# A change to a kernel

A Trainium2 kernel in Tile. Each change is traced through the code before it is run; then its result is given, and at the end why.

## The inputs

From the reference program:

~~~python
kernel_name = 'mk_gnn_ffn_d1_gnn_r8_0ffe34'
~~~

The reference program's inputs, by name, type and shape:

~~~text
x: float32 [6250, 256]
src: int32 [100000]
dst: int32 [100000]
L0_gnn_W: float32 [256, 256]
L0_gnn_att_src: float32 [8, 32]
L0_gnn_att_dst: float32 [8, 32]
L0_gnn_bias: float32 [256]
L0_gnn_ln_scale: float32 [256]
L0_gnn_ln_bias: float32 [256]
L0_ffn_W_gat: float32 [256, 16]
L0_ffn_att_src: float32 [4, 4]
L0_ffn_att_dst: float32 [4, 4]
L0_ffn_b_gat: float32 [16]
L0_ffn_ln_gamma: float32 [16]
L0_ffn_ln_beta: float32 [16]
L0_ffn_W1: float32 [4, 256, 512]
L0_ffn_b1: float32 [4, 512]
L0_ffn_W2: float32 [4, 512, 256]
L0_ffn_b2: float32 [4, 256]
L0_ffn_edge_index: int32 [2, 131072]
~~~

## The kernel

This version passes the check below. Parts that the changes do not touch are left out, as marked.

~~~python
import math
from contextlib import ExitStack
import concourse.bass as bass
import concourse.tile as tile
from concourse import mybir
from concourse._compat import with_exitstack
from concourse.masks import make_identity
F32 = mybir.dt.float32
F16 = mybir.dt.float16
BF = mybir.dt.bfloat16
I32 = mybir.dt.int32
I16 = mybir.dt.int16
AF = mybir.ActivationFunctionType
OP = mybir.AluOpType
AX = mybir.AxisListType
P = 128
N = 6250
NT = 49
D = 256
BIG = 1.0e30
OOB = 1048576.0
EPS = 1e-5
WS = 256.0
TB = 7
HOLD = 44
ZP = 3
KP = 35
KM = 2
KT = 1
BT = 3, 8, 12, 13, 13
NS = 20
YA = 4
XD = 0
XB = 7
YG = 5
SB = 3
NB = 4
NBB = 3
YBB = 5
LE = 3
SF = 16
LP = 6
LB = 0
PST = 1
GP = 7
ZLAG = 2
FAR = 64
S0 = 80
SG = 20
RG = 30
EG = 2, 0
EF = 1, 0
def raw(t, off, ap):
    return bass.AP(tensor=t.tensor, offset=t.offset + off, ap=ap)
def ioff(ap):
    return bass.IndirectOffsetOnAxis(ap=ap, axis=0)
class Phase:
    def __init__(self, name, nch, heads, ch, ends, cut=None, split=False):
# ... lines 59 to 67 left out
        self.split = split
        self.cut = nch if cut is None else cut
        self.groups, self.tiles = [], []
        for lo, hi in ((0, self.cut), (self.cut, nch)):
            c0 = lo
            while c0 < hi:
                n = self.g if hi - c0 > ends[0] * self.g else self.g // 2 if hi - c0 > ends[1] * self.g else self.g // 4
                n = min(n - c0 % n, hi - c0)
                self.groups.append((c0, n))
                c0 += n
            n = ((hi - lo - 1) % 127 + 32) // 32 * 32 - 1 if hi - lo > 127 else hi - lo
            while lo < hi:
                self.tiles.append((lo, min(n, hi - lo)))
                lo += n
                n = 127
        self.q7 = len(self.tiles)
        self.nm = sum(c0 < self.cut for c0, _ in self.tiles)
class K:
    def __init__(self, ctx, tc, a, out):
        self.ctx, self.tc, self.nc, self.a, self.out = ctx, tc, tc.nc, a, out
        self.const = ctx.enter_context(tc.tile_pool(name="const", bufs=1))
        self.dram = ctx.enter_context(tc.tile_pool(name="dram", bufs=1, space=bass.MemoryType.DRAM))
        self.misc = ctx.enter_context(tc.tile_pool(name="misc", bufs=3, space=bass.MemoryType.PSUM))
    def ps(self, name="m"):
        return self.misc.tile([P, 512], F32, tag="misc", name=name)
    def constants(self):
        nc, c = self.nc, self.const
        nc.scalar.preload_act_table_set("natural_log_exp_and_others")
        self.ident = c.tile([P, P], F32, name="ident")
        make_identity(nc, self.ident)
        self.iota = c.tile([P, P], F32, name="iota")
        nc.gpsimd.iota(self.iota, pattern=[[1, P]], base=0, channel_multiplier=0,
                       allow_small_or_imprecise_dtypes=True)
        self.iota_b = c.tile([P, P], BF, name="iota_b")
        nc.vector.tensor_copy(self.iota_b, self.iota)
        self.diff = diff = self.ec.tile([P, P], F32, name="diff")
        nc.gpsimd.iota(diff, pattern=[[1, P]], base=0, channel_multiplier=-1,
                       allow_small_or_imprecise_dtypes=True)
        self.sd = self.ec.tile([P, 2, P], BF, name="sd")
        self.su = self.ec.tile([P, 2, P], F32, name="su")
        for t, i, v in ((self.sd, 0, 1), (self.sd, 1, 1 - P), (self.su, 0, -1), (self.su, 1, P - 1)):
            nc.vector.tensor_scalar(t[:, i, :], diff, float(v), None, op0=OP.is_equal)
        self.node = c.tile([P, 2, NT], F32, name="node")
        nc.gpsimd.iota(self.node, pattern=[[FAR * P, 2], [P, NT]], base=0, channel_multiplier=1,
                       allow_small_or_imprecise_dtypes=True)
        self.iota16 = self.ec.tile([P, SB * P], I16, name="iota16")
        nc.gpsimd.iota(self.iota16, pattern=[[1, SB * P]], base=0, channel_multiplier=0)
        self.crow = self.ec.tile([8, P], F32, name="crows")
        nc.gpsimd.iota(self.crow, pattern=[[P, P]], base=-P, channel_multiplier=P * P,
                       allow_small_or_imprecise_dtypes=True)
        self.plus = c.tile([P, 1], F32, name="plus1")
        nc.vector.memset(self.plus, 1.0)
        self.none = c.tile([P, 1], F32, name="minus1")
        nc.vector.memset(self.none, -1.0)
    def expander(self, ph, tmp):
        nc = self.nc
        w = P * ph.h
        t = tmp.tile([P, P, ph.h], F32, tag="S0", name=f"expf{ph.n}")
        nc.gpsimd.iota(t, pattern=[[1, P], [0, ph.h]], base=0, channel_multiplier=-1,
                       allow_small_or_imprecise_dtypes=True)
        ph.exp = ph.pool.tile([P, w], BF, name=f"exp{ph.n}")
        nc.vector.tensor_scalar(ph.exp, t.rearrange("p a b -> p (a b)"), 0.0, None, op0=OP.is_equal)
    def structure(self, ph, dstf, srcf, tmp):
        nc, c, q = self.nc, self.const, ph.q
        n = ph.n
        if ph.split:
            ph.start = self.starts_matmul(ph, dstf, tmp)
        else:
            ph.start = self.starts_gather(ph, dstf, tmp)
        iota_q = self.iota[:, None, :].to_broadcast([P, q, P])
        iss = tmp.tile([P, q, P], F32, tag="S5", name=f"iss{n}")
        nc.vector.tensor_tensor(iss[:, :, 1:], dstf[:, :, 1:], dstf[:, :, : P - 1], op=OP.not_equal)
        nc.vector.memset(iss[:, :, 0:1], 1.0)
        ph.pen = ph.pool.tile([P, q, P + 1], BF, name=f"pen{n}")
# ... lines 142 to 144 left out
        seg = tmp.tile([P, q, P], F32, tag="S1", name=f"seg{n}")
        for i in range(q):
            nc.vector.tensor_tensor_scan(seg[:, i, :], iss[:, i, :], iss[:, i, :], 0.0, OP.max, OP.max)
        if ph.split:
            ph.segT = ph.pool.tile([P, q * P], BF, name=f"segT{n}")
        ph.srcT = ph.pool.tile([P, q * P], I32, name=f"srcT{n}")
        for src, dst in ((srcf, ph.srcT),) + (((seg, ph.segT),) if ph.split else ()):
            for i0 in range(0, q, 4):
                m = min(4, q - i0)
                pt = self.psr.tile([P, 512], F32, tag="srt", name="trn")
# ... lines 155 to 158 left out
        cols = tmp.tile([P, 3, q], F32, tag="cols", name=f"cols{n}")
# ... lines 160 to 162 left out
        ph.hidx = ph.pool.tile([P, q], I32, name=f"hidx{n}")
        nc.vector.tensor_scalar(ph.hidx, dstf[:, :, 0], float(N - 1), None, op0=OP.min)
        st, pn = ph.start(0)
        ph.ne = c.tile([P, NT], F32, name=f"ne{n}")
        nc.vector.tensor_tensor(ph.ne, pn[:, :NT], st[:, :NT], op=OP.is_gt)
        ph.aidx = c.tile([P, NT], I32, name=f"aidx{n}")
        nc.vector.tensor_tensor(ph.aidx, st[:, :NT], ph.ne, op=OP.mult)
        ph.used = c.tile([P, 1], I32, name=f"used{n}")
        nc.vector.tensor_copy(ph.used, st[:, NT - 1:NT])
        nc.vector.scalar_tensor_tensor(st[:, :NT], ph.ne, -OOB, st[:, :NT], op0=OP.mult, op1=OP.add)
        ph.zidx = ph.pool.tile([P, NT], I32, name=f"zidx{n}")
        nc.vector.tensor_scalar(ph.zidx, st[:, :NT], OOB, None, op0=OP.add)
        if ph.split:
            st, pn = ph.start(1)
            ph.mult = c.tile([P, NT], F32, name=f"mult{n}")
# ... lines 178 to 180 left out
    def squares(self, ph, tmp):
        nc, q, n = self.nc, ph.q, ph.n
        ph.SQ = self.dram.tile([5, q * P * P], BF, name=f"SQ{n}")
        def parts(x, hi, lo, m, tag):
            i = tmp.tile(m, I32, tag=tag[0], name="sqi")
            j = tmp.tile(m, I32, tag=tag[1], name="sqj")
            nc.vector.tensor_tensor(i, x, x, op=OP.mult)
            nc.vector.tensor_single_scalar(j, i, P - 1, op=OP.bitwise_and)
            nc.scalar.copy(lo, j)
            nc.vector.tensor_single_scalar(i, i, 16383 - (P - 1), op=OP.bitwise_and)
            nc.scalar.copy(hi, i)
        rq = [tmp.tile([P, q, P], BF, tag=t, name=f"rq{n}") for t in ("S0", "S2", "S5", "efsrc")]
# ... lines 193 to 197 left out
        row = tmp.tile([1, 5, P], BF, tag="cnt", name=f"sqr{n}")
# ... lines 199 to 201 left out
        rd = self.dram.tile([5, P], BF, name=f"sqd{n}")
        nc.sync.dma_start(rd.rearrange("(o s) e -> o s e", o=1), row)
        ph.sqr = ph.pool.tile([5, P], BF, name=f"sqc{n}")
        nc.sync.dma_start(ph.sqr, rd)
    def starts_matmul(self, ph, dstf, tmp):
        nc, q, n = self.nc, ph.q, ph.n
        hl = tmp.tile([P, q, 2, P], BF, tag="S2", name=f"hl{n}")
        di = tmp.tile([P, q, P], I32, tag="S3", name=f"di{n}")
        d2 = tmp.tile([P, q, P], I32, tag="S4", name=f"dj{n}")
# ... lines 211 to 215 left out
        rd = tmp.tile([P, q, 2, P + 1], BF, tag="S0", name=f"rd{n}")
        nc.vector.memset(rd[:, :, 0, 0:1], 1.0)
        nc.vector.memset(rd[:, :, 1, 0:1], 0.0)
        for i in range(q):
            pr = self.psr.tile([P, 512], F32, tag="srt", name="prev")
# ... lines 221 to 228 left out
    def starts_gather(self, ph, dstf, tmp):
        nc, q, n = self.nc, ph.q, ph.n
        rows = self.dram.tile([q * P, P], F32, name=f"dst{n}")
        nc.sync.dma_start(rows.rearrange("(q p) e -> p q e", p=P), dstf)
        hi = tmp.tile([P, 2, q], I32, tag="c7", name=f"hi{n}")
        hb = tmp.tile([P, 2, q], BF, name=f"hb{n}")
# ... lines 235 to 238 left out
        ol = tmp.tile([P, q, P], BF, tag="S2", name=f"ol{n}")
        oh = tmp.tile([P, q, NT], BF, tag="S4", name=f"oh{n}")
# ... lines 241 to 243 left out
        ph_ = self.pst.tile([P, 512], F32, tag="pst", name="hist")
        for i in range(q):
            nc.tensor.matmul(ph_[:, :NT], lhsT=ol[:, i, :], rhs=oh[:, i, :], start=(i == 0), stop=(i == q - 1))
        hs = tmp.tile([P, 2, NT], F32, tag="none", name=f"hs{n}")
        nc.vector.tensor_copy(hs[:, 0, :], ph_[:, :NT])
        up = tmp.tile([P, 2, P], F32, tag="S0", name=f"up{n}")
        nc.vector.memset(up[:, 0, :], 1.0)
        nc.vector.tensor_scalar(up[:, 1, :], self.diff, 0.0, None, op0=OP.is_gt)
        pc = self.pst.tile([P, 512], F32, tag="pst", name="smaller")
        for j in range(2):
            nc.tensor.matmul(pc[:, j * NT:(j + 1) * NT], lhsT=up[:, j, :], rhs=hs[:, 0, :], start=True, stop=True)
        ct = tmp.tile([P, 2, NT], F32, tag="less", name=f"ct{n}")
# ... lines 256 to 260 left out
        ci = tmp.tile([P, NT], I32, tag="zh", name=f"ci{n}")
        nc.vector.tensor_copy(ci, ct[:, 1, :])
        st = tmp.tile([P, NT + 1], F32, tag="st", name=f"st{n}")
        nc.vector.memset(st[:, NT:], 0.0)
        cnt = tmp.tile([P, NT], F32, tag="cnt", name=f"cnt{n}")
        for k in range(NT):
            r = tmp.tile([P, P], F32, tag="ind", name="crows", bufs=16)
# ... lines 268 to 273 left out
    def successors(self, st):
        nc = self.nc
        pn = self.psr.tile([P, 512], F32, tag="srt", name="next")
        nc.tensor.matmul(pn[:, :NT], lhsT=self.su[:, 0, :], rhs=st[:, :NT], start=True, stop=False)
        nc.tensor.matmul(pn[:, :NT], lhsT=self.su[:, 1, :], rhs=st[:, 1:], start=False, stop=True)
        return pn
    def starts(self, ph, half, rd, dstf, tmp):
        nc, q, n = self.nc, ph.q, f"{ph.n}{half}"
        st = tmp.tile([P, NT + 1], F32, tag="st", name=f"st{n}")
        nc.vector.memset(st[:, NT:], 0.0)
        cnt = tmp.tile([P, NT], F32, tag="cnt", name=f"cnt{n}")
        for k0 in range(0, NT, SB):
            m = min(SB, NT - k0)
            ind = [tmp.tile([P, SB * P], BF, tag="ind", name=f"ind{n}", bufs=16) for _ in range(q)]
# ... lines 288 to 290 left out
            pr = (self.psr.tile([P, 512], F32, tag="srt", name="rows") if k0 // SB % 2 else
                  self.pst.tile([P, 512], F32, tag="pst", name="rows"))
# ... lines 293 to 298 left out
            for j in range(m):
                less = tmp.tile([P, P], F32, tag="less", name="less")
# ... lines 301 to 307 left out
    def chains(self, ph, cols, tmp):
        nc, c, q, n = self.nc, self.const, ph.q, ph.n
        L = q * P
        W = L + 4
        hd = self.dram.tile([3, W], F32, name=f"hd{n}")
        for i in range(3):
            nc.sync.dma_start(raw(hd, i * W + 2, [[1, P], [P, q]]), cols[:, i, :])
        padding = tmp.tile([1, 3, 2], F32, tag="padding", name=f"padding{n}")
# ... lines 316 to 319 left out
        h3 = tmp.tile([q, 3, P], F32, tag="S2", name=f"h3{n}")
        l3 = tmp.tile([q, 3, P], F32, tag="S3", name=f"l3{n}")
        sl = tmp.tile([q, 2, P], F32, tag="S4", name=f"sl{n}")
# ... lines 323 to 334 left out
        crow = tmp.tile([q, P], F32, tag="S5", name=f"crow{n}")
# ... lines 336 to 340 left out
        sd = self.dram.tile([q, 2, P], F32, name=f"sd{n}")
        nc.sync.dma_start(sd, sl)
        srow = [tmp.tile([1, L], F32, tag=f"S{i}", name=f"srow{i}{n}") for i in range(2)]
# ... lines 344 to 347 left out
        LP = ph.tiles[-1][0] + P + 1
        WP = max(LP, L) + 1
        hvd = self.dram.tile([3, WP], F32, name=f"hvd{n}")
# ... lines 351 to 353 left out
        none = tmp.tile([1, 3, WP - L], F32, tag="none", name=f"none{n}")
# ... lines 355 to 359 left out
        c7 = tmp.tile([P, 3, ph.q7], F32, tag="c7", name=f"c7{n}")
        hrow = tmp.tile([P, ph.q7, P], F32, tag="S0", name=f"hrow{n}")
        runs = []
        for i, (c0, _) in enumerate(ph.tiles):
            if runs and c0 == ph.tiles[i - 1][0] + 127:
                runs[-1][1] += 1
            else:
                runs.append([i, 1])
        for lo, m in runs:
            o = ph.tiles[lo][0]
# ... lines 370 to 382 left out
        ph.gidx = ph.pool.tile([P, ph.q7], I32, name=f"gidx{n}")
        ph.sidx = ph.pool.tile([P, ph.q7], I32, name=f"sidx{n}")
        nc.vector.tensor_copy(ph.gidx, c7[:, 1, :])
        nc.vector.tensor_copy(ph.sidx, c7[:, 2, :])
        hvr = tmp.tile([P, ph.q7], F32, tag="hvr", name=f"hvr{n}")
        nc.vector.scalar_tensor_tensor(hvr, c7[:, 0, :], 0.0, c7[:, 0, :], op0=OP.is_ge, op1=OP.add)
        nc.vector.tensor_scalar(hvr, hvr, 1.0, None, op0=OP.subtract)
        ph.L = ph.pool.tile([P, ph.q7, P], F32, name=f"L{n}")
        nc.vector.tensor_tensor(ph.L, hrow, hvr[:, :, None].to_broadcast([P, ph.q7, P]), op=OP.is_equal)
        ph.pc = ph.pool.tile([ph.h, ph.q7, P + 1], BF, name=f"pc{n}")
# ... lines 393 to 398 left out
    def zinit(self, ph, tmp):
        nc = self.nc
        rows = ph.nch * P
        ph.Z = self.dram.tile([rows, ph.h], F32, name=f"Z{ph.n}")
        ph.Zh = self.dram.tile([ph.q * P, ph.h], F32, name=f"Zh{ph.n}")
        ph.P = self.dram.tile([rows, ph.w2], F32, name=f"P{ph.n}")
        tot = rows * ph.h // P
        big = tmp.tile([P, 512], F32, tag="S4", name="bigneg")
# ... lines 407 to 411 left out
    def pinit(self, ph, tmp, anchors):
        nc = self.nc
        zc = tmp.tile([P, 512], F32, name="zeros")
        nc.vector.memset(zc, 0.0)
        tot = (ph.nch - ph.cut) * ph.w2
        zp = ph.P[ph.cut * P:, :].rearrange("(p a) w -> p (a w)", p=P)
        for i, o in enumerate(range(0, tot, 512)):
            m = min(512, tot - o)
            with self.tc.issue_after(anchors[i % len(anchors)][1]):
                nc.scalar.dma_start(zp[:, o:o + m], zc[:, :m])
    def zfill(self, ph, adst, ks, before):
        nc = self.nc
        for k in ks:
            s = nc.gpsimd.indirect_dma_start(
                out=ph.Z[:, :], out_offset=ioff(ph.zidx[:, k:k + 1]), in_=adst[:, k, :],
                in_offset=None, bounds_check=ph.nch * P - 1, oob_is_err=False)
            for o in before:
                self.tc.declare_no_dep(s.ins, o.ins, reason="rows of other nodes")
            before.append(s)
    def zheads(self, ph, adtab, tmp):
        nc = self.nc
        zh = tmp.tile([P, ph.q, ph.h], F32, tag="zh", name=f"zh{ph.n}")
        for i in range(ph.q):
            nc.gpsimd.indirect_dma_start(
                out=zh[:, i, :], out_offset=None, in_=adtab[:, :], in_offset=ioff(ph.hidx[:, i:i + 1]),
                bounds_check=N - 1, oob_is_err=False)
        nc.sync.dma_start(ph.Zh.rearrange("(q p) h -> p q h", p=P), zh)
    def group(self, ph, gi, table, gp, wp):
        nc, H, C, F = self.nc, ph.h, ph.c, ph.f
        c0, n = ph.groups[gi]
        R = n * H
        qi, cc = c0 // P, c0 % P
        hg = ph.g // 2
        ga = [gp.tile([P, hg, ph.w2], F32, tag="ga", name="ga") for _ in range(0, n, hg)]
        parts = [(x, i * hg, min(n - i * hg, hg)) for i, x in enumerate(ga)]
        for i in range(n):
            pool = nc.gpsimd.indirect_dma_start(
                out=ga[i // hg][:, i % hg, :ph.w1], out_offset=None, in_=table[:, :],
                in_offset=ioff(ph.srcT[:, c0 + i:c0 + i + 1]), bounds_check=N - 1, oob_is_err=False)
        zl = wp.tile([P, ph.g, H], F32, tag="zl", name="zl")
        nc.sync.dma_start(zl[1:, :n, :], ph.Z.rearrange("(c e) h -> e c h", e=P)[1:, c0:c0 + n, :])
        nc.sync.dma_start(zl[0:1, :n, :], ph.Zh.rearrange("(o c) h -> o c h", o=1)[:, c0:c0 + n, :])
        asr = wp.tile([P, ph.g, H], F32, tag="asr", name="asr")
# ... lines 455 to 457 left out
        if not ph.split:
            sq = wp.tile([5, ph.g * P], BF, tag="sq", name="sq")
# ... lines 460 to 466 left out
        pe = wp.tile([P, P + 1], F32, tag="pe", name="pe")
        act = nc.scalar.copy(pe[:R], pen)
        t = wp.tile([P, 4, P], F32, tag="t", name="t")
# ... lines 470 to 477 left out
        wm = wp.tile([P, 2, P], F32, tag="wm", name="wm")
# ... lines 479 to 487 left out
    def group_sums(self, ph, state, wp, rp, sub, per_bank, banks=(), first=None):
        nc, H, C, F = self.nc, ph.h, ph.c, ph.f
        c0, n, ga, sq = state
        for s0 in range(0, n, sub):
# ... lines 492 to 497 left out
            if ph.split:
                gb = wp.tile([P, 3, sub, ph.w2], BF, tag="gb", name="gb", bufs=32 // sub)
# ... lines 500 to 504 left out
            M = wp.tile([P, sub, P], BF if ph.split else F32, tag="M", name="M", bufs=32 // sub if ph.split else 2)
# ... lines 506 to 509 left out
            else:
                pd = self.md.tile([P, sub, P], F32, tag="md", name="md")
# ... lines 512 to 515 left out
            ob = wp.tile([P, sub, ph.w2], F32, tag="ob", name="ob", bufs=32 // sub if ph.split else 2)
            for b0 in range(0, m, per_bank):
                mb = min(per_bank, m - b0)
                turn = b0 // per_bank % (2 + len(banks))
                if turn < 2:
                    po = rp.tile([P, 512], F32, tag="po", name="po")
                else:
                    po = banks[turn - 2][0].tile([P, 512], F32, tag=banks[turn - 2][1], name="po")
# ... lines 524 to 532 left out
    def carry_rows(self, ph, q, prev, cp, end=None):
# ... lines 534 to 536 left out
        r0 = cp.tile([P, ph.w2], F32, tag="r0", name="r0")
# ... lines 538 to 545 left out
    def carry(self, ph, q, r0, cp):
# ... lines 547 to 549 left out
        m0 = cp.tile([H, 3, P], F32, tag="m0", name="m0")
# ... lines 551 to 558 left out
        sc = cp.tile([P, 2, H], F32, tag="sc", name="sc")
# ... lines 560 to 563 left out
        g = cp.tile([P, ph.w2], F32, tag="g", name="g")
# ... lines 565 to 567 left out
    def carry_gather(self, ph, q, cp):
        nc = self.nc
        rows = sum(ph.tiles[q]) * P
        ag = cp.tile([P, ph.w2], F32, tag="ag", name="ag")
        nc.gpsimd.indirect_dma_start(
            out=ag, out_offset=None, in_=ph.P[:rows, :], in_offset=ioff(ph.gidx[:, q:q + 1]),
            bounds_check=rows - 1, oob_is_err=False)
        return ag
    def carry_add(self, ph, g, ag, cp):
        nc, H = self.nc, ph.h
        e = cp.tile([P, 3, H], F32, tag="e", name="e")
        nc.vector.tensor_tensor(e[:, 0, :], ag[:, ph.w1:], g[:, ph.w1:], op=OP.max)
        nc.vector.tensor_tensor(e[:, 1, :], ag[:, ph.w1:], e[:, 0, :], op=OP.subtract)
        nc.vector.tensor_tensor(e[:, 2, :], g[:, ph.w1:], e[:, 0, :], op=OP.subtract)
        nc.scalar.activation(e[:, 1:, :], e[:, 1:, :], AF.Exp)
        gs = cp.tile([P, ph.w2], F32, tag="gs", name="gs")
        self.scale_rows(ph, ag, e[:, 1, :])
        self.scale_rows(ph, g, e[:, 2, :], gs)
        nc.vector.tensor_tensor(ag[:, :ph.w1], ag[:, :ph.w1], gs[:, :ph.w1], op=OP.add)
        nc.vector.tensor_copy(ag[:, ph.w1:], e[:, 0, :])
    def carry_put(self, ph, q, ag):
        rows = sum(ph.tiles[q]) * P
        self.nc.gpsimd.indirect_dma_start(
            out=ph.P[:rows, :], out_offset=ioff(ph.sidx[:, q:q + 1]), in_=ag, in_offset=None,
            bounds_check=rows - 1, oob_is_err=False)
    def after(self, instructions):
        st = ExitStack()
        for i in instructions:
            st.enter_context(self.tc.issue_after(i))
        return st
# ... lines 598 to 607 left out
            def rest():
                with self.tc.If(ph.reach > ph.cut * P):
                    list(self.some(ph, table, gp, wp, rp, cp, sub, per_bank,
                                   range(ng, len(ph.groups)), range(nm, ph.q7), []))
# ... lines 612 to 647 left out
    def scale_rows(self, ph, x, s, out=None):
        nc, H, C, F = self.nc, ph.h, ph.c, ph.f
        out = x if out is None else out
        nc.vector.tensor_tensor(out[:, :F].rearrange("p (h c) -> p h c", h=H),
                                x[:, :F].rearrange("p (h c) -> p h c", h=H),
                                s[:, :, None].to_broadcast([P, H, C]), op=OP.mult)
        nc.vector.tensor_tensor(out[:, F:ph.w1], x[:, F:ph.w1], s, op=OP.mult)
    def rstd(self, out, var, tmp, tag, scale=1.0):
        nc = self.nc
        n = var.shape[-1]
        v = tmp.tile([P, 3, n], F32, tag=f"rs{tag}{n}", name="rs", bufs=2)
        x, y, t = (v[:, i, :n] for i in range(3))
        nc.vector.tensor_scalar(x, var, scale, EPS, op0=OP.mult, op1=OP.add)
        nc.scalar.activation(t, x, AF.Ln)
        nc.scalar.activation(y, t, AF.Exp, scale=-0.5)
        nc.vector.tensor_tensor(t, y, y, op=OP.mult)
        nc.vector.scalar_tensor_tensor(t, t, -0.5, x, op0=OP.mult, op1=OP.mult)
        nc.vector.scalar_tensor_tensor(out, t, 1.5, y, op0=OP.add, op1=OP.mult)
    def load_rows(self, eng, tile_, src, k0, m, cols):
        full = m if (k0 + m) * P <= N else m - 1
        if full:
            eng.dma_start(tile_[:, :full, :], src[k0 * P:(k0 + full) * P, :].rearrange("(k p) d -> p k d", p=P))
        if full < m:
            r = N - (k0 + full) * P
            eng.dma_start(tile_[:r, full, :], src[(k0 + full) * P:N, :])
    def store_rows(self, dst, tile_, k0, m, eng=None):
        eng = eng or self.nc.sync
        full = m if (k0 + m) * P <= N else m - 1
        if full:
            eng.dma_start(dst[k0 * P:(k0 + full) * P, :].rearrange("(k p) d -> p k d", p=P), tile_[:, :full, :])
        if full < m:
            r = N - (k0 + full) * P
            eng.dma_start(dst[(k0 + full) * P:N, :], tile_[:r, full, :])
    def phase0(self, ph, p0, rp):
        nc, a, c = self.nc, self.a, self.const
        H = 8
        wc = self.ec.tile([P, 2, D + 2 * H], F32, name="wc")
        nc.scalar.dma_start(wc[:, :, :D], a["L0_gnn_W"].rearrange("(k p) d -> p k d", p=P))
        att = p0.tile([P, 2, D], F32, name="att")
        for i, nm in enumerate(("L0_gnn_att_src", "L0_gnn_att_dst")):
            nc.scalar.dma_start(att[:, i, :], raw(a[nm], 0, [[0, P], [1, D]]))
        wa = p0.tile([P, 2, D], F32, name="wa")
# ... lines 690 to 693 left out
        self.T1 = self.dram.tile([N, D + H], F32, name="T1")
        self.AD1 = self.dram.tile([N, H], F32, name="AD1")
        self.ad1 = self.ec.tile([P, NT, H], F32, name="ad1")
        self.mv = self.ec.tile([P, NT, 2], F32, name="mv")
        self.rs = self.ec.tile([P, NT], F32, name="rs0")
        self.nmr = self.ec.tile([P, NT], F32, name="nmr")
        self.XN = self.dram.tile([NT * P, D], F32, name="XN")
# ... lines 701 to 703 left out
    def phase0_rows(self, b, p0, rp, wc):
        nc, a, H = self.nc, self.a, 8
        k0 = b * TB
        x = p0.tile([P, TB, D], F32, tag="x", name="x", bufs=2)
# ... lines 708 to 710 left out
        st = p0.tile([P, TB, 6], F32, tag="st6", name="st6", bufs=2)
# ... lines 712 to 718 left out
        for i0 in range(0, TB, 2):
            m = min(2, TB - i0)
            pt = self.ps("xT")
            xn = p0.tile([P, 2, D], F32, tag="xn", name="xn", bufs=3)
# ... lines 723 to 731 left out
            xT = p0.tile([P, 4, P], F32, tag="xnT", name="xnT", bufs=3)
            nc.scalar.copy(xT[:, :2 * m].rearrange("p a b -> p (a b)"), pt[:, :2 * m * P])
            for i in range(m):
                k = k0 + i0 + i
                po = rp.tile([P, 512], F32, tag="po", name="po")
# ... lines 737 to 739 left out
                t = p0.tile([P, D + 2 * H], F32, tag="t1", name="t1", bufs=4)
# ... lines 741 to 744 left out
    def bcast(self, name, m, pool=None):
        t = (pool or self.const).tile([P, m], F32, name=f"bc_{name}")
        self.nc.scalar.dma_start(t, raw(self.a[name], 0, [[0, P], [1, m]]))
        return t
    def residuals(self, p, anchors):
        nc, a = self.nc, self.a
        lb = self.bcast("L0_gnn_ln_bias", D, self.ec)
        g = p.tile([1, D], F32, tag="rx", name="gbias")
        gs = p.tile([1, 3, D], BF, tag="ro", name="gparts")
# ... lines 754 to 759 left out
        self.GB = self.dram.tile([3, D], BF, name="GB")
        nc.scalar.dma_start(self.GB.rearrange("(o s) d -> o s d", o=1), gs)
        self.XB = self.dram.tile([NT * P, D], F32, name="XB")
        for k in range(0, NT, 2):
            m = min(2, NT - k)
            with self.tc.issue_after(anchors[2 + k * RG // NT][0]):
                x = p.tile([P, 2, D], F32, tag="rx" if k % 4 else "ro", name="rx")
# ... lines 767 to 769 left out
                nc.vector.tensor_tensor(x[:, :m], x[:, :m], lb[:, None, :].to_broadcast([P, m, D]), op=OP.add)
                nc.sync.dma_start(self.XB[k * P:(k + m) * P, :].rearrange("(k p) d -> p k d", p=P), x[:, :m])
    def gnn_edges(self, ph, tmp):
        nc, a = self.nc, self.a
        out = []
        E = a["dst"].shape[0]
        full = E // P
        fq = full // P
        for nm, pad in (("dst", 8191), ("src", 0)):
            ti = tmp.tile([P, ph.q, P], I32, tag="S3" if nm == "dst" else "S1", name=f"ei{nm}")
# ... lines 780 to 787 left out
            tf = tmp.tile([P, ph.q, P], F32, tag=f"ef{nm}", name=f"ef{nm}")
            if nm == "src":
                nc.vector.tensor_scalar(tf, ti, float(N - 1), None, op0=OP.min)
            else:
                nc.vector.tensor_scalar(tf, ti, 8191.0, None, op0=OP.min)
            out.append(tf)
        return out
    def sort_edges(self, ph, tmp, sp, out, anchors):
        nc, a = self.nc, self.a
        ei = a["L0_ffn_edge_index"]
        T = 1024
        pi = sp.tile([P, 1], I32, name="pi")
        nc.gpsimd.iota(pi, pattern=[[0, 1]], base=0, channel_multiplier=1)
        bit = sp.tile([P, 8], I32, name="bit")
# ... lines 802 to 805 left out
        sgn = sp.tile([P, 9], F32, name="sgn")
        nc.vector.tensor_scalar(sgn[:, :8], bit, -2.0, 1.0, op0=OP.mult, op1=OP.add)
        chg = sp.tile([P, 8], F32, name="chg")
        nc.vector.tensor_copy(chg[:, 0:1], sgn[:, 0:1])
        nc.vector.tensor_tensor(chg[:, 1:8], sgn[:, 1:8], sgn[:, 0:7], op=OP.mult)
        def buf(nm):
            return sp.tile([P, T], F32, tag="key", name=nm, bufs=2)
        steps = [0]
        def step(x, j, flip=False):
            steps[0] += 1
            if steps[0] <= S0:
                with self.tc.issue_after(self.early):
                    return step_(x, j, flip)
            with self.tc.issue_after(anchors[1 + (steps[0] - S0) * SG // (153 - S0)][0]):
                return step_(x, j, flip)
        def step_(x, j, flip):
            y = buf("y")
            xv = x.rearrange("p (n w d) -> p n w d", w=2, d=j)
            yv = y.rearrange("p (n w d) -> p n w d", w=2, d=j)
            lo, hi, oh = xv[:, :, 0, :], xv[:, :, 1, :], yv[:, :, 1, :]
            if flip:
                hi, oh = hi[:, :, ::-1], oh[:, :, ::-1]
            nc.vector.tensor_tensor(yv[:, :, 0, :], lo, hi, op=OP.min)
            nc.vector.tensor_tensor(oh, lo, hi, op=OP.max)
            return y
        x = buf("x0")
        e2 = ei.rearrange("s (p t) -> s p t", p=P)
        for t in range(0, T, 512):
            k = x[:, t:t + 512].bitcast(I32)
            si = sp.tile([P, 512], I32, tag="rx", name="si")
            di = sp.tile([P, 512], I32, tag="ro", name="dii")
# ... lines 837 to 854 left out
        for s in range(1, 8):
            y = buf("ys")
            nc.vector.tensor_scalar(y, x, chg[:, s:s + 1], None, op0=OP.mult)
            x = self.flip_pt(y, buf, sp)
# ... lines 859 to 867 left out
        kd = self.dram.tile([P, T], F32, name="keys")
        nc.sync.dma_start(kd, x)
        kt = tmp.tile([P, ph.q, P], F32, tag="S0", name="kt")
        nc.sync.dma_start(kt, kd.rearrange("a t -> (a t)").rearrange("(q p e) -> p q e", p=P, e=P))
        ki = kt.bitcast(I32)
        kj = tmp.tile([P, ph.q, P], I32, tag="S1", name="kj")
        nc.vector.tensor_single_scalar(kj, ki, 13, op=OP.logical_shift_right)
        nc.vector.tensor_single_scalar(kj, kj, 16383, op=OP.bitwise_and)
        tf = tmp.tile([P, ph.q, P], F32, tag="efdst", name="sdst")
        nc.vector.tensor_copy(tf, kj)
        out.append(tf)
        kj2 = tmp.tile([P, ph.q, P], I32, tag="S2", name="kj2")
        nc.vector.tensor_single_scalar(kj2, ki, 8191, op=OP.bitwise_and)
        tf = tmp.tile([P, ph.q, P], F32, tag="efsrc", name="ssrc")
        nc.vector.tensor_copy(tf, kj2)
        out.append(tf)
    def flip_pt(self, x, buf, sp):
        nc = self.nc
        y = buf("yt")
        for h in range(2):
            pt = self.psr.tile([P, 512], F32, tag="srt", name="srt")
            for b in range(4):
                o = (h * 4 + b) * P
                nc.tensor.transpose(pt[:, b * P:(b + 1) * P], x[:, o:o + P], self.ident)
            nc.scalar.copy(y[:, h * 512:(h + 1) * 512], pt)
        return y
    def weights(self, wp, anchors):
        nc, a, c = self.nc, self.a, self.const
        self.wd = self.dram.tile([8, P, 2, 1024], F16, name="wd")
        self.b1 = c.tile([P, 4, 4], F32, name="b1")
        nc.scalar.dma_start(self.b1, a["L0_ffn_b1"].rearrange("e (f p) -> p e f", p=P))
        for e in range(4):
            for i, src, w in ((e, a["L0_ffn_W1"][e].rearrange("(k p) f -> p k f", p=P), 512),
                              (e + 4, a["L0_ffn_W2"][e].rearrange("(f p) d -> p f d", p=P), 256)):
                for h in range(2):
                    with self.tc.issue_after(anchors[8 + 3 * i + h][1]):
                        s = wp.tile([P, 512], F32, tag="wst", name="wst")
                        m = 512 // w
                        nc.scalar.dma_start(s.rearrange("p (k f) -> p k f", f=w), src[:, h * m:(h + 1) * m])
                        hl = wp.tile([P, 2, 512], F16, tag="whl", name="whl")
                        self.split(hl[:, 0], hl[:, 1], s)
                        nc.sync.dma_start(self.wd[i][:, :, h * 512:(h + 1) * 512], hl)
        H = 4
        wg = self.wg = c.tile([P, 2, 24], F32, name="wg")
        nc.scalar.dma_start(wg[:, :, :16], a["L0_ffn_W_gat"].rearrange("(k p) d -> p k d", p=P))
        t = wp.tile([P, 2, 16], F32, name="wgt")
        at = wp.tile([P, 2, 16], F32, name="wga")
# ... lines 915 to 920 left out
    def split(self, hi, lo, x):
        nc = self.nc
        nc.scalar.mul(hi, x, WS)
        nc.vector.scalar_tensor_tensor(lo, x, WS, hi, op0=OP.mult, op1=OP.subtract)
    def nodes1(self, ph, nx, np_, rp, pf, tp):
        nc, c = self.nc, self.const
        sc = self.bcast("L0_gnn_ln_scale", D, np_)
        self.Y = self.dram.tile([5, NT * P, D], F32, name="Y")
        self.xf = [self.slot([P, 2, 4, P], F32, "xf") for _ in range(-(-NT // 4))]
        self.w1, self.w2 = [], []
        for e in range(4):
            self.w1.append(self.slot([P, 2, 2, 512], F16, "w1", e == 3))
            self.w2.append(self.slot([P, 2, 4, 256], F16, "w2", e == 3))
        self.T2 = self.dram.tile([N, 20], F32, name="T2")
        self.AD2 = self.dram.tile([N, 4], F32, name="AD2")
        self.t2 = c.tile([P, NT, 24], F32, name="t2")
        one = np_.tile([3, P], BF, name="one")
        nc.vector.memset(one, 1.0)
        gb = np_.tile([3, D], BF, name="gb")
        nc.scalar.dma_start(gb, self.GB)
        before, done = [], []
        for b, k0 in enumerate(range(0, NT, NB)):
            nb = min(NB, NT - k0)
            A = np_.tile([P, NB, ph.w1], F32, tag="A", name="A", bufs=NBB)[:, :nb, :]
            for i in range(nb):
                self.gather_a(ph, A[:, i, :], k0 + i)
            done.append(range(k0, k0 + nb))
            rc = np_.tile([P, NB, 8], F32, tag="rc", name="rc", bufs=4)[:, :nb]
            nc.vector.tensor_scalar(rc, A[:, :, D:D + 8], 1e-16, None, op0=OP.add)
            nc.vector.reciprocal(rc, rc)
            nc.vector.tensor_tensor(rc, rc, ph.ne[:, k0:k0 + nb, None].to_broadcast([P, nb, 8]), op=OP.mult)
            ys = np_.tile([P, NB, D], F32, tag="ys", name="ys", bufs=YBB)[:, :nb, :]
            sm = np_.tile([P, NB], F32, tag="s0", name="sums", bufs=4)[:, :nb]
            for i in range(nb):
                k = k0 + i
                xb = np_.tile([P, D], F32, tag="xb", name="xb", bufs=3)
                nc.sync.dma_start(xb, self.XN[k * P:(k + 1) * P, :])
                z = A[:, i, :D]
                eng = nc.gpsimd if k >= NB * NBB and k % ZP == 1 else nc.vector
                eng.tensor_tensor(z.rearrange("p (h c) -> p h c", h=8), z.rearrange("p (h c) -> p h c", h=8),
                                        rc[:, i, :, None].to_broadcast([P, 8, 32]), op=OP.mult)
                pz = (rp.tile([P, 512], F32, tag="po", name="pz") if i % 2 else
                      pf.tile([P, 512], F32, tag=("pm", "py")[i // 2 % 2], name="pz"))
# ... lines 964 to 966 left out
                q = np_.tile([P, D], F32, tag="q", name="q", bufs=3)
                nc.scalar.activation(q, pz[:, :D], AF.Exp, bias=self.none)
                nc.vector.scalar_tensor_tensor(ys[:, i, :], q, 1.0, pz[:, :D], op0=OP.min, op1=OP.max,
                                               accum_out=sm[:, i:i + 1])
            nm, var, scale = self.moments(ys, sm, np_)
            if k0 == HOLD // NB * NB:
                for w in self.w1 + self.w2:
                    nc.vector.tensor_copy(w[:, 0, 0, 0:1], ys[:, 0, 0:1])
            rs = np_.tile([P, NB], F32, tag="nrs", name="nrs", bufs=4)[:, :nb]
            self.rstd(rs, var, np_, "1", scale)
            for i in range(nb):
                k = k0 + i
                y = ys[:, i, :]
                xb = np_.tile([P, D], F32, tag="xb2", name="xb2", bufs=4)
                nc.sync.dma_start(xb, self.XB[k * P:(k + 1) * P, :])
                nc.vector.scalar_tensor_tensor(y, y, nm[:, i:i + 1], sc, op0=OP.add, op1=OP.mult)
                nc.vector.scalar_tensor_tensor(y, y, rs[:, i:i + 1], xb, op0=OP.mult, op1=OP.add)
                nc.sync.dma_start(self.Y[4, k * P:(k + 1) * P, :], y)
            mean, var, _ = self.moments(ys, None, np_)
            rs2 = np_.tile([P, 2, NB], F32, tag="nrs2", name="nrs2", bufs=4)[:, :, :nb]
            self.rstd(rs2[:, 0], var, np_, "2")
            nc.vector.scalar_tensor_tensor(rs2[:, 1], mean, -1.0, rs2[:, 0], op0=OP.mult, op1=OP.mult)
            for i in range(nb):
                k = k0 + i
                xn = np_.tile([P, D], F32, tag="xn2", name="xn2", bufs=3)
                if k % 4 < XD:
                    nc.vector.tensor_scalar(xn, ys[:, i, :], rs2[:, 0, i:i + 1], rs2[:, 1, i:i + 1],
                                            op0=OP.mult, op1=OP.add)
                else:
                    nc.scalar.activation(xn, ys[:, i, :], AF.Identity, bias=rs2[:, 1, i:i + 1],
                                         scale=rs2[:, 0, i:i + 1])
                pt = self.ps("x2T")
# ... lines 999 to 1002 left out
                if i == 0:
                    pg = tp.tile([P, NB, 24], F32, tag="tp", name="t2p")
# ... lines 1005 to 1011 left out
    def moments(self, x, sums, np_):
        nc, m = self.nc, x.shape[1]
        if sums is not None:
            w = np_.tile([P, 2, NB], F32, tag="mw", name="mw", bufs=4)[:, :, :m]
            nc.vector.tensor_scalar(w[:, 0], sums, -1.0 / D, None, op0=OP.mult)
            for i in range(m):
                j = np_.tile([P, D], F32, tag="sq", name="sq", bufs=1)
                nc.scalar.activation(j, x[:, i, :], AF.Square, bias=w[:, 0, i:i + 1], accum_out=w[:, 1, i:i + 1])
            return w[:, 0], w[:, 1], 1.0 / D
        mv = np_.tile([P, NB, 2], F32, tag="mv", name="mv", bufs=8)[:, :m]
        st = np_.tile([P, NB, 6], F32, tag="st6", name="nst", bufs=8)[:, :m]
# ... lines 1023 to 1026 left out
    def slot(self, shape, dtype, name, last=False):
        return self.lx.tile(shape, dtype, tag="last" if last else "slot", name=name, bufs=2 if last else NS)
    def gather_a(self, ph, A, k):
        return self.nc.gpsimd.indirect_dma_start(
            out=A, out_offset=None, in_=ph.P[:, :], in_offset=ioff(ph.aidx[:, k:k + 1]),
            bounds_check=ph.nch * P - 1, oob_is_err=False)
    def experts(self, fp, pf):
        nc = self.nc
        for e in range(4):
            for w, i in ((self.w1[e], e), (self.w2[e], e + 4)):
                nc.scalar.dma_start(w.rearrange("p s k f -> p s (k f)"), self.wd[i])
        b2 = fp.tile([P, 4, D], F32, name="b2")
        nc.scalar.dma_start(b2, raw(self.a["L0_ffn_b2"], 0, [[0, P], [D, 4], [1, D]]))
        self.xs = []
        for e in range(4):
            for b in range(-(-NT // 4)):
                nt = min(4, NT - b * 4)
                if e == 0:
                    x = self.slot([P, 2, 2, 512], F16, "xs")
                    xv = x.rearrange("p s j (k t) -> p s j k t", t=P)
                    nc.scalar.copy(xv[:, 0, :, :nt], self.xf[b][:, :, :nt])
                    nc.vector.tensor_tensor(xv[:, 1, :, :nt], self.xf[b][:, :, :nt], xv[:, 0, :, :nt], op=OP.subtract)
                    self.xs.append(x)
                T = nt * P
                t0 = b * 512
                hh = fp.tile([P, 4, 512], F16, tag="hh", name="hh", bufs=2)
                hl = fp.tile([P, 4, 512], F16, tag="hl", name="hl", bufs=2)
                for f in range(4):
                    pm = pf.tile([P, 512], F32, tag="pm", name="pm")
                    n = 0
                    for ww, xx in ((0, 0), (1, 0), (0, 1)):
                        for j in range(2):
                            nc.tensor.matmul(pm[:, :T], lhsT=self.w1[e][:, ww, j, f * P:(f + 1) * P],
                                             rhs=self.xs[b][:, xx, j, :T], start=(n == 0), stop=(n == 5))
                            n += 1
                    ge = fp.tile([P, 512], F32, tag="ge", name="ge", bufs=3)
                    gelu = nc.scalar.activation(ge[:, :T], pm[:, :T], AF.Gelu, bias=self.b1[:, e, f:f + 1],
                                                scale=1.0 / WS)
                    nc.vector.tensor_copy(hh[:, f, :T], ge[:, :T])
                    nc.vector.tensor_tensor(hl[:, f, :T], ge[:, :T], hh[:, f, :T], op=OP.subtract)
                self.gelu = gelu.ins
                yb = fp.tile([P, 4, D], F32, tag="yb", name="yb", bufs=2)
                for t in range(0, nt, 2):
                    m = min(2, nt - t)
                    py = pf.tile([P, 512], F32, tag="py", name="py")
                    for u in range(m):
                        n = 0
                        for f in range(4):
                            for xx, ww in ((hh, 0), (hh, 1), (hl, 0)):
                                nc.tensor.matmul(py[:, u * D:(u + 1) * D], lhsT=xx[:, f, (t + u) * P:(t + u + 1) * P],
                                                 rhs=self.w2[e][:, ww, f, :], start=(n == 0), stop=(n == 11))
                                n += 1
                    nc.vector.scalar_tensor_tensor(
                        yb[:, t:t + m, :], py[:, :m * D].rearrange("p (a d) -> p a d", a=m), 1.0 / WS,
                        b2[:, e:e + 1, :].to_broadcast([P, m, D]), op0=OP.mult, op1=OP.add)
                nc.sync.dma_start(self.Y[e, t0:t0 + T, :].rearrange("(k p) d -> p k d", p=P), yb[:, :nt, :])
    def loops(self, ph, np_):
        nc = self.nc
        V = nc.vector
        far = np_.tile([P, 20], F32, name="far")
# ... lines 1087 to 1089 left out
        e = np_.tile([P, 2, NT, 4], F32, name="le")
        q = np_.tile([P, NT, 4], F32, name="lq")
# ... lines 1092 to 1101 left out
        w = np_.tile([P, NT // 2 + 1, 16], F32, name="lw")
# ... lines 1103 to 1109 left out
    def nodes2_begin(self, ffn, np_, anchors):
        nc, a = self.nc, self.a
        bg = self.bcast("L0_ffn_b_gat", 16)
        lg = self.bcast("L0_ffn_ln_gamma", 16)
        lb = self.bcast("L0_ffn_ln_beta", 16)
        ear = np_.tile([P, 4, 4], F32, name="ear")
        nc.gpsimd.iota(ear, pattern=[[1, 4], [-1, 4]], base=0, channel_multiplier=0,
                       allow_small_or_imprecise_dtypes=True)
        nc.vector.tensor_scalar(ear, ear, 0.5, None, op0=OP.is_gt)
        V = nc.vector
        lh = np_.tile([P, 4], F32, name="lh")
        V.tensor_reduce(lh, lb.rearrange("p (h e) -> p e h", h=4), axis=AX.X, op=OP.add)
        top = np_.tile([P, NT], F32, name="top")
        V.tensor_scalar(top, ffn.ne, 0.5, 2.0 * BIG, op0=OP.subtract, op1=OP.mult)
        self.g2 = bg, lg, lh, ear, top
        self.ys = [self.load_y(k) for k in range(NS + 2 + YA)]
    def load_y(self, k):
        i = k % (NS + 2 + YA)
        if i < YA:
            y = self.ya.tile([P, 4, D], F32, tag="y", name="ya", bufs=YA)
        else:
            y = self.slot([P, 4, D], F32, "y", i >= NS + YA)
        self.nc.sync.dma_start(y, self.Y[:4, k * P:(k + 1) * P, :].rearrange("e p d -> p e d"))
        return y
    def nodes2(self, ph, np_, anchors):
        nc = self.nc
        with self.after((self.gelu, anchors[-1][1])):
            nc.scalar.preload_act_table_set("natural_log_exp_and_others")
        As, batches = [], []
        for nb in BT:
            batches.append((sum(m for _, m in batches), nb))
        for k0, nb in batches:
            A = np_.tile([P, nb, ph.w2], F32, name=f"A2{k0}")
            for i in range(nb):
                nc.gpsimd.indirect_dma_start(
                    out=A[:, i, :], out_offset=None, in_=ph.P[:, :], in_offset=ioff(ph.aidx[:, k0 + i:k0 + i + 1]),
                    bounds_check=ph.nch * P - 1, oob_is_err=False)
            As.append(A)
        gates = []
        for i, (k0, nb) in enumerate(batches):
            gates.append(self.gates(k0, nb, As[i], ph, np_))
            if i:
                self.combine(*batches[i - 1], gates[i - 1], np_)
        self.combine(*batches[-1], gates[-1], np_)
    def gates(self, k0, nb, A, ph, np_):
        nc = self.nc
        V = nc.vector
        bg, lg, lb, ear, top = self.g2
        def tl(shape, nm, bufs=1):
            n = math.prod(shape)
            t = np_.tile([P, n // nb * max(BT)], F32, tag=nm, name=nm, bufs=bufs)[:, :n]
            names = "abc"[:len(shape)]
            return t.rearrange(f"p ({' '.join(names)}) -> p {' '.join(names)}", **dict(zip(names, shape)))
# ... lines 1163 to 1170 left out
        M = tl([nb, 4], "gM")
        V.tensor_tensor(M, m, s, op=OP.max)
# ... lines 1173 to 1222 left out
    def combine(self, k0, nb, gw, np_):
        nc = self.nc
        V = nc.vector
        for i in range(nb):
            k = k0 + i
            r = min(P, N - k * P)
            x1 = np_.tile([P, D], F32, tag="x1", name="x1", bufs=XB)
            nc.sync.dma_start(x1, self.Y[4, k * P:(k + 1) * P, :])
            y = self.ys[k]
            late = k >= KP
            three = not late and k % KM < KT
            n = 3 if three else 2
            dg = np_.tile([P, 3, P], F32, tag="dg", name="dg", bufs=3)
            pb = self.ps("gb2")[:, :D]
            if not late:
                nc.tensor.matmul(pb, lhsT=self.ident, rhs=x1, start=True, stop=False)
            for u in range(n):
                nc.scalar.mul(dg[:, u, :], self.ident, gw[:, i, 1 + u:2 + u])
                nc.tensor.matmul(pb, lhsT=dg[:, u, :], rhs=y[:, 1 + u, :], start=(u == 0 and late), stop=(u == n - 1))
            o = np_.tile([P, D], F32, tag="o", name="o", bufs=3)
            V.scalar_tensor_tensor(o, y[:, 0, :], gw[:, i, 0:1], pb, op0=OP.mult, op1=OP.add)
            if late:
                nc.scalar.mul(y[:, 3, :], y[:, 3, :], gw[:, i, 3:4])
                nc.gpsimd.tensor_tensor(x1, x1, y[:, 3, :], op=OP.add)
                V.tensor_tensor(o, o, x1, op=OP.add)
            elif not three:
                V.scalar_tensor_tensor(o, y[:, 3, :], gw[:, i, 3:4], o, op0=OP.mult, op1=OP.add)
            nc.sync.dma_start(self.out[k * P:k * P + r, :], o[:r])
            if k + NS + 2 + YA < NT:
                self.ys.append(self.load_y(k + NS + 2 + YA))
@with_exitstack
def kernel_body(ctx, tc, args, out):
    nc = tc.nc
    k = K(ctx, tc, args, out)
    gnn = Phase("g", -(-args["dst"].shape[0] // P), 8, 32, EG)
    ffn = Phase("f", args["L0_ffn_edge_index"].shape[1] // P, 4, 4, EF, cut=603, split=True)
    early = ExitStack()
    k.ec = early.enter_context(tc.tile_pool(name="ec", bufs=1))
    gnn.pool, ffn.pool = k.ec, k.const
    k.constants()
    tmp = early.enter_context(tc.tile_pool(name="tmp", bufs=1))
    k.pst = early.enter_context(tc.tile_pool(name="pst", bufs=PST, space=bass.MemoryType.PSUM))
    k.md = early.enter_context(tc.tile_pool(name="md", bufs=1, space=bass.MemoryType.PSUM))
    k.psr = early.enter_context(tc.tile_pool(name="psr", bufs=1, space=bass.MemoryType.PSUM))
    k.rp = rp = early.enter_context(tc.tile_pool(name="rp", bufs=2, space=bass.MemoryType.PSUM))
    dstf, srcf = k.gnn_edges(gnn, tmp)
    cols = k.structure(gnn, dstf, srcf, tmp)
    with tc.tile_pool(name="p0", bufs=1) as p0:
# ... lines 1271 to 1279 left out
    gp = early.enter_context(tc.tile_pool(name="gp", bufs=GP))
    wp = early.enter_context(tc.tile_pool(name="wp", bufs=2))
    cp = early.enter_context(tc.tile_pool(name="cp", bufs=1))
    sp = early.enter_context(tc.tile_pool(name="sp", bufs=1))
# ... lines 1284 to 1293 left out
    tmp2 = ctx.enter_context(tc.tile_pool(name="tmp2", bufs=1))
    gp2 = ctx.enter_context(tc.tile_pool(name="gp2", bufs=6))
    wp2 = ctx.enter_context(tc.tile_pool(name="wp2", bufs=2))
    rp2 = ctx.enter_context(tc.tile_pool(name="rp2", bufs=2, space=bass.MemoryType.PSUM))
    pf = ctx.enter_context(tc.tile_pool(name="pf", bufs=1, space=bass.MemoryType.PSUM))
    cp2 = ctx.enter_context(tc.tile_pool(name="cp2", bufs=2))
    k.lx = ctx.enter_context(tc.tile_pool(name="lx", bufs=1))
    if True:
        with tc.tile_pool(name="n1", bufs=1) as n1, \
                tc.tile_pool(name="tp", bufs=1, space=bass.MemoryType.PSUM) as tp:
# ... lines 1304 to 1308 left out
        k.lag = 1
        anchors = k.edges(ffn, k.T2, gp2, wp2, rp2, cp2, SF, SF)
        k.pinit(ffn, tmp2, anchors)
        with k.after(anchors[LP]):
            k.loops(ffn, tmp2)
        k.ya = ctx.enter_context(tc.tile_pool(name="ya", bufs=1))
        with tc.tile_pool(name="fp", bufs=1) as fp:
            k.experts(fp, pf)
    n2 = ctx.enter_context(tc.tile_pool(name="n2", bufs=1))
    k.nodes2_begin(ffn, n2, anchors)
    k.rest()
    k.nodes2(ffn, n2, anchors)
_INS = ['x', 'src', 'dst', 'L0_gnn_W', 'L0_gnn_att_src', 'L0_gnn_att_dst', 'L0_gnn_bias', 'L0_gnn_ln_scale',
        'L0_gnn_ln_bias', 'L0_ffn_W_gat', 'L0_ffn_att_src', 'L0_ffn_att_dst', 'L0_ffn_b_gat', 'L0_ffn_ln_gamma',
        'L0_ffn_ln_beta', 'L0_ffn_W1', 'L0_ffn_b1', 'L0_ffn_W2', 'L0_ffn_b2', 'L0_ffn_edge_index']
_OUTS = [((6250, 256), 'float32')]
def kernel(**inputs):
# ... lines 1326 to 1332 left out
    for name in _INS:
        a = _np.ascontiguousarray(inputs[name])
        arrays[f"in_{name}_dram"] = a
        args[name] = nc.dram_tensor(f"in_{name}_dram", a.shape, _mybir.dt.from_np(a.dtype), kind="ExternalInput").ap()
    outs = []
    for i, (shape, dtype) in enumerate(_OUTS):
        dt = _mybir.dt.from_np(_np.dtype(dtype))
        outs.append(nc.dram_tensor(f"out_{i}_dram", shape, dt, kind="ExternalOutput").ap())
# ... lines 1341 to 1345 left out
~~~

## The check

Each version is built for the chip and then run in the instruction-level simulator with its race detector on. The run must end, and the outputs must be finite and agree with the reference within bounds. A version can fail by a data race, a semaphore race, a deadlock, NaN or inf, wrong values, a read of memory that it has not written, or a refusal by the build. The simulator fills memory that was never written with NaN and refuses most reads of bytes that still belong to an earlier tile. Tile gives a tile its slot at its first write; tiles of one tag take their slots in the order in which the code first writes them, while other ready work may be reordered; a deadlock over slots is found when the kernel is built. The race detector takes semaphore waits and drains, with what follows from them, as order. Queue order serves between TensorE's matmuls and transposes, except in the row-tile case below; on another engine it does not order a compute instruction's write after an earlier compute instruction's read, whatever the distance. It also counts as data races, when nothing orders them, two engines on one PSUM bank and 32-partition quadrant, reads included; two matmuls from different row tiles of one tiling mode into one bank and quadrant; and two Pool instructions in which different Q7 cores both read or both write the same 16 partitions, the cores being counted from each operand's start partition. A wait on an engine's compute instruction covers its earlier compute instructions. Most reads of SBUF or PSUM bytes last written under another tensor's name are refused, padding included.

## Change 1, to the kernel above

~~~diff
--- before.py
+++ after.py
@@ -24,14 +24,14 @@
 TB = 7
 HOLD = 44
 ZP = 3
-KP = 35
+KP = 38
 KM = 2
 KT = 1
-BT = 3, 8, 12, 13, 13
+BT = 3,8,12,13,13
 NS = 20
 YA = 4
+YX = 4
 XD = 0
-XB = 7
 YG = 5
 SB = 3
 NB = 4
@@ -1122,19 +1122,21 @@
         top = np_.tile([P, NT], F32, name="top")
         V.tensor_scalar(top, ffn.ne, 0.5, 2.0 * BIG, op0=OP.subtract, op1=OP.mult)
         self.g2 = bg, lg, lh, ear, top
-        self.ys = [self.load_y(k) for k in range(NS + 2 + YA)]
+        self.ys = [self.load_y(k) for k in range(YA + NS + 2)]
     def load_y(self, k):
-        i = k % (NS + 2 + YA)
-        if i < YA:
-            y = self.ya.tile([P, 4, D], F32, tag="y", name="ya", bufs=YA)
-        else:
-            y = self.slot([P, 4, D], F32, "y", i >= NS + YA)
+        i = k % self.ny
+        for n, pool, tag in self.yslots:
+            if i < n:
+                break
+            i -= n
+        y = pool.tile([P, 4, D], F32, tag=tag, name="y", bufs=n)
         self.nc.sync.dma_start(y, self.Y[:4, k * P:(k + 1) * P, :].rearrange("e p d -> p e d"))
         return y
     def nodes2(self, ph, np_, anchors):
         nc = self.nc
         with self.after((self.gelu, anchors[-1][1])):
             nc.scalar.preload_act_table_set("natural_log_exp_and_others")
+        self.ys += [self.load_y(k) for k in range(YA + NS + 2, self.ny)]
         As, batches = [], []
         for nb in BT:
             batches.append((sum(m for _, m in batches), nb))
@@ -1226,7 +1228,7 @@
         for i in range(nb):
             k = k0 + i
             r = min(P, N - k * P)
-            x1 = np_.tile([P, D], F32, tag="x1", name="x1", bufs=XB)
+            x1 = self.xp.tile([P, D], F32, tag="ga", name="x1")
             nc.sync.dma_start(x1, self.Y[4, k * P:(k + 1) * P, :])
             y = self.ys[k]
             late = k >= KP
@@ -1248,8 +1250,8 @@
             elif not three:
                 V.scalar_tensor_tensor(o, y[:, 3, :], gw[:, i, 3:4], o, op0=OP.mult, op1=OP.add)
             nc.sync.dma_start(self.out[k * P:k * P + r, :], o[:r])
-            if k + NS + 2 + YA < NT:
-                self.ys.append(self.load_y(k + NS + 2 + YA))
+            if k + self.ny < NT:
+                self.ys.append(self.load_y(k + self.ny))
 @with_exitstack
 def kernel_body(ctx, tc, args, out):
     nc = tc.nc
@@ -1315,6 +1317,10 @@
         with tc.tile_pool(name="fp", bufs=1) as fp:
             k.experts(fp, pf)
     n2 = ctx.enter_context(tc.tile_pool(name="n2", bufs=1))
+    yx = ctx.enter_context(tc.tile_pool(name="yx", bufs=1))
+    k.yslots = (YA, k.ya, "y"), (NS, k.lx, "slot"), (2, k.lx, "last"), (2, wp2, "M"), (YX, yx, "y")
+    k.ny = sum(n for n, _, _ in k.yslots)
+    k.xp = gp2
     k.nodes2_begin(ffn, n2, anchors)
     k.rest()
     k.nodes2(ffn, n2, anchors)
~~~

### Trace

1. The diff, hunk by hunk.
 - Constants: `KP` goes 35 to 38, `YX = 4` is new, `XB` is removed; `BT` only changes spacing.
 - `nodes2_begin`: still 4+20+2 = 26 loads. `load_y` now picks pool, tag and bufs from `self.yslots` by `k % self.ny`.
 - `nodes2`: loads k = 26..`ny`-1 before the A gathers.
 - `combine`: `x1` moves from `np_` tag "x1" (7 bufs) to `self.xp`, tag "ga". The refill distance becomes `self.ny`.
 - `kernel_body`: new pool `yx`; `k.yslots`, `k.ny` and `k.xp = gp2` are set before `nodes2_begin`.

2. Size of the rotation. The sum is 4+20+2+2+4 = 32. For k=0..3 the loop breaks at ya. k=4: i=4, minus 4 gives 0, so lx "slot". k=23: i=19, still "slot". k=24, 25: 24-4-20 = 0, 1, so "last". k=26, 27: 0, 1 in `wp2` "M". k=28..31: 0..3 in `yx`. The first 26 placements equal the old ones, and the bufs passed (4, 20, 2) equal the old ones, including `NS` and 2 in `slot`.

3. Is `self.ys[k]` still tile k? After `nodes2_begin` the list has 26 entries; `self.ys += [... range(YA + NS + 2, self.ny)]` appends 26..31. `combine` at k=0 appends load_y(32), and so on up to k=16, which appends 48; at k=17, 49 < 49 is false. The list ends with 49 entries, in order. Entries 32..35 go to ya, and 36..48 (i=4..16) to "slot". Index and tile agree.

4. Does a y tile fit tag "M"? For ffn, `M = wp.tile([P, sub, P], BF ...` with sub = `SF` = 16 takes 16*128*2 = 4096 bytes per partition. y takes 4*256*4 = 4096 bytes. The bufs are `32 // sub` = 2, and yslots passes 2. Both size and count agree, so the slot does not grow.

5. Does x1 fit tag "ga"? `ga` is `[P, hg, ph.w2]` F32. The Phase lines that set g and w2 are left out; the printed uses (`n * H` rows in a 128-partition tile, w1 = F+H, w2 = w1+H) suggest g=32, hg=16, w2=24, so 1536 bytes against 1024 for x1. If x1 were larger, a tag is sized to the largest of its tiles anyway. The count is the pool default, 6.

6. Can y(26) overwrite an M tile still wanted by the edge work? `k.rest()` is written before `k.nodes2`, and the loads 26..31 are inside `nodes2`, so the last M tile is first written before y(26). Y(26) therefore waits for a released M slot, whose readers are the edge matmuls. None of these reads y. No cycle arises.
 The same would not be so clear if 26 and 27 were loaded in `nodes2_begin`, ahead of `rest`: the y tiles would hold both M slots until `combine`, which follows `rest`. The split of the loads avoids exactly that.

7. The same question for x1 in "ga": all x1 tiles are first written in `combine`, after `rest`. The ga tiles are read by `group_sums` inside the edge stage. Six x1 tiles rotate: x1(6) needs x1(0)'s last reader. For k=0 that is the identity matmul; for a late k=38 it is `V.tensor_tensor(o, o, x1, ...)`. Neither depends on x1(k+6). No slot cycle.

8. A slot leaving a `tc.If` block: some M and ga tiles are written only inside `with self.tc.If(ph.reach > ph.cut * P)`. Must the later DMA be ordered after a block that may be skipped? The block is scheduled as one unit, and the unchanged gathers already read `ph.P`, written by `carry_put` in that block, so a dependency out of it is an ordinary tracked one. The new slots use the same mechanism.

9. Cycle over the refills: load_y(32) needs ya slot 0, released after combine k=0 has read `y[:, 0..3]`. It is written after those reads. For k=16, load_y(48) takes a "slot" place, likely that of y(16). Readers of y(k) precede load_y(k+32) in the code. Tiles 26, 27 and 28..31 are never refilled, since 58 > 48. No deadlock.

10. Source data of the new loads: `self.Y[:4, k*P:(k+1)*P, :]` for k=26..31 is DRAM written by `experts` for all batches b=0..12, 49 tiles in total. They are read under the same name. x1 reads `Y[4, ...]`, written in `nodes1` for all 49 tiles. The DMA fills all 128 partitions and all 256 columns of x1, so no old ga bytes are read.

11. `KP = 38`. k=35: 35%2=1, so `three` false, n=2; the identity matmul has start=True, then u=0 start=False, and u=1 stop=True; y3 is added on VectorE. k=36: `three` true, n=3, with `dg[:, 2]` scaled by `gw[:, i, 3:4]`, and o takes y0 plus pb. k=37 is like 35. k=38 is late: start at u=0, x1 added through GpSimd. Each expert and x1 is counted once. dg is sized for 3, and `pb` is 1 KiB in one bank. GpSimd touches only x1 and y, both SBUF.

12. Space. `yx` adds 4*4096 = 16384 bytes; the removed x1 tag gives back 7*1024 = 7168. The net is +9216 bytes in the final stage. `fp` is closed before `n2` opens and held b2 4096, hh 8192, hl 8192, ge 6144, yb 8192, together 34816 bytes. Visible n2 tags: A2 49*96 = 4704, dg 4608, o 3072, top 196, small ones; about 12.7 KB. With yx that is about 29 KB, leaving about 5.7 KB of the fp footprint plus whatever was free. The `gates` temporaries are largely left out (at 208 bytes for [13,4] and 832 for [13,4,4]), so the total cannot be formed. This is the open risk.

13. Pool order and names: `yx` is entered after `n2` on the same ctx; ya, lx, wp2 and gp2 are all on ctx and still open. `XB` has no remaining printed use. `k.yslots` and `k.ny` exist before `nodes2_begin` reads them.

14. Weighing. No ordering, index, value or ownership fault was found. The riskiest new access is the write of y(26) and y(27) into the "M" slots; it is closed by its place after `k.rest()` and by the equal 4096 bytes and 2 bufs. The remaining doubt is a build refusal for SBUF space from the 9 KiB of net growth. The forecast is that the version passes.

Verdict before the run: it passes the check (chance of passing: 77 in 100).

### Result

The version passed the check.

## Why change 1 passed

A near version deadlocked:

~~~text
DeadlockException: Deadlock detected!
Tile M_26036 (needed by I-25863, BassTileConditionalBlock from kernel.py::609) is waiting for a slot of tag 'M' (without tag= or offset=, a tile's tag is its name) of pool 'wp2' (bufs=2); all of that tag's slots are held by y_25851, y_25853.
Tile y_29592 (needed by I-29593, InstDMACopy from kernel.py::1133) is waiting for a slot of tag 'y' (without tag= or offset=, a tile's tag is its name) of pool 'ya' (bufs=4); all of that tag's slots are held by y_25799, y_25801, y_25803, y_25805.
[cut]
~~~

From that version to this one:

~~~diff
--- before.py
+++ after.py
@@ -25,5 +25,5 @@
 HOLD = 44
 ZP = 3
-KP = 30
+KP = 38
 KM = 2
 KT = 1
@@ -1123,5 +1123,5 @@
         V.tensor_scalar(top, ffn.ne, 0.5, 2.0 * BIG, op0=OP.subtract, op1=OP.mult)
         self.g2 = bg, lg, lh, ear, top
-        self.ys = [self.load_y(k) for k in range(self.ny)]
+        self.ys = [self.load_y(k) for k in range(YA + NS + 2)]
     def load_y(self, k):
         i = k % self.ny
@@ -1137,4 +1137,5 @@
         with self.after((self.gelu, anchors[-1][1])):
             nc.scalar.preload_act_table_set("natural_log_exp_and_others")
+        self.ys += [self.load_y(k) for k in range(YA + NS + 2, self.ny)]
         As, batches = [], []
         for nb in BT:
~~~

The change lets y tiles borrow the two "M" slots of `wp2`, which the edge stage also uses. The easiest place to break is the order of first writes against `k.rest()`, since its `self.tc.If(...)` body runs further groups through `self.some(...)`.

This version keeps `range(YA + NS + 2)`, that is k = 0..25, in `nodes2_begin`. Those tiles use only `ya`, "slot" and "last". It adds k = 26..31 in `nodes2`, after `k.rest()`. So y(26) and y(27) ask for "M" slots only after the conditional block's M tiles have been written and can be released.

The near version ran `range(self.ny)` in `nodes2_begin`, before `rest`. The message shows `M_26036`, needed by the conditional block I-25863, waiting while `y_25851` and `y_25853` hold both slots; these are likely k = 26 and 27. Their only readers are in `combine`, written after `rest`. The second line shows a later y load waiting for a `ya` slot, likely a refill, which needs `combine` to free one.

That slots of a tag are granted in code order is Tile's stated rule; the held slots come from the message, and the cycle closes in the code: `combine` needs `gates`, whose gathers read `ph.P`, written in the block. `KP` also differs (30 to 38), but it only chooses how `combine` adds terms and has no part in this cycle.

`x1` in "ga" is safe for the same reason: it is first written in `combine`.

On a chip. No chip run of this version is shown, and a pass in the simulator leaves that open.

The trace in hindsight. The forecast was right. Step 6 decided it: it placed y(26) and y(27) after `k.rest()` and named loading them in `nodes2_begin` as the dangerous alternative, which the near run confirms. Steps 4, 7 and 9 add that size and count match (4096 bytes, 2 bufs), that six x1 slots rotate freely, and that refills stop after k = 16. Step 5's 1536 bytes rests on left-out Phase lines; step 8 rests partly on the left-out body of `some`; step 12 could not form the total because `gates` is mostly left out. The pass settles space for this build (+9216 bytes net in the counted tags), the absence of a slot cycle, and the order on the paths that ran as far as the race detector sees it.

To carry over. When a later stage's tiles borrow a tag of an earlier pool, check that their first writes come after the last block, conditional ones included, that still takes that tag, or that a borrower written before that block can be released without waiting for it.
